# A change to a kernel

A Trainium2 kernel in raw Bass. Each change is traced through the code before it is run; then its result is given, and at the end why.

## The inputs

From the reference program:

~~~python
kernel_name = 'mk_gnn_preln_d1_gnn_r8_10062d'
_drawn_inputs = setup_inputs
def setup_inputs(seed: int=0):
    np.random.seed(seed)
    _w = jnp.asarray
    def _rec_inputs():
        import jax
        import jax.numpy as jnp
        _gk = jax.random.key(seed)
        x = -0.0003713 + 1 * jax.random.normal(jax.random.fold_in(_gk, 1), (6250, 256), jnp.float32)
        _s = jax.random.randint(jax.random.fold_in(_gk, 2), (50000,), 0, 6250, jnp.int32)
        _d = jax.random.randint(jax.random.fold_in(_gk, 3), (50000,), 0, 6250, jnp.int32)
        _loop = jnp.arange(6250, dtype=jnp.int32)
        src = jnp.concatenate([_s, _d, _loop])
        dst = jnp.concatenate([_d, _s, _loop])
        _o = jnp.argsort(dst, stable=True)
        src = src[_o]
        dst = dst[_o]
        edge_attr_96 = -4.21973e-05 + 0.999841 * jax.random.normal(jax.random.fold_in(_gk, 12), (106250, 96), jnp.float32)
        return (x, src, dst, edge_attr_96)
    x, src, dst, edge_attr_96 = _rec_inputs()
    def _L0_gnn_setup():
        import jax, jax.numpy as jnp
        import numpy as np
        N_NODES = 6250
        N_EDGES = 100000
        EDGE_F = 96
        NODE_F = 256
        GLOB_F = 64
        HIDDEN = 1024
        N_GRAPHS = 8
        MLP_IN = NODE_F + 3 * EDGE_F + GLOB_F
        key = jax.random.key(seed)
        ks = jax.random.split(key, 9)
        x = jax.random.normal(ks[0], (N_NODES, NODE_F), dtype=jnp.float32)
        edge_attr = jax.random.normal(ks[1], (N_EDGES, EDGE_F), dtype=jnp.float32)
        u = jax.random.normal(ks[2], (N_GRAPHS, GLOB_F), dtype=jnp.float32)
        W1 = jax.random.normal(ks[3], (MLP_IN, HIDDEN), dtype=jnp.float32) * (1.0 / np.sqrt(MLP_IN))
        b1 = jax.random.normal(ks[4], (HIDDEN,), dtype=jnp.float32) * 0.01
        W2 = jax.random.normal(ks[5], (HIDDEN, NODE_F), dtype=jnp.float32) * (1.0 / np.sqrt(HIDDEN))
        b2 = jax.random.normal(ks[6], (NODE_F,), dtype=jnp.float32) * 0.01
        edge_index = jax.random.randint(ks[7], (2, N_EDGES), 0, N_NODES, dtype=jnp.int64 if jax.config.jax_enable_x64 else jnp.int32)
        batch = jnp.sort(jax.random.randint(ks[8], (N_NODES,), 0, N_GRAPHS, dtype=jnp.int32))
        return {'x': x, 'edge_attr': edge_attr, 'u': u, 'W1': W1, 'b1': b1, 'W2': W2, 'b2': b2, 'edge_index': edge_index, 'batch': batch}
    _L0_gnn_all = _L0_gnn_setup()
    _L0_gnn_in = {k: v for k, v in _L0_gnn_all.items() if k in ('u', 'W1', 'b1', 'W2', 'b2')}
    del _L0_gnn_all
    return {'x': x, 'src': src, 'dst': dst, 'edge_attr_96': edge_attr_96, 'L0_gnn_u': _L0_gnn_in['u'], 'L0_gnn_W1': _L0_gnn_in['W1'], 'L0_gnn_b1': _L0_gnn_in['b1'], 'L0_gnn_W2': _L0_gnn_in['W2'], 'L0_gnn_b2': _L0_gnn_in['b2']}
def setup_inputs(seed=0):
    import zlib
    import numpy as np
    out = dict(_drawn_inputs(seed))
    spreads = {}
    factors = {'L0_gnn_b1': 8.0, 'L0_gnn_b2': 8.0}
    for name, (base, spread) in spreads.items():
        noise = np.random.default_rng([zlib.crc32(name.encode()), seed]).standard_normal(out[name].shape)
        drawn = base * np.exp(spread * noise) if base else spread * noise
        out[name] = jnp.asarray(drawn.astype(out[name].dtype))
    for name, factor in factors.items():
        out[name] = (out[name] * factor).astype(out[name].dtype)
    return out
~~~

## The kernel

This version passes the check below. Parts that the changes do not touch are left out, as marked.

~~~python
import itertools
import concourse.bass as bass
from concourse import mybir
P = 128
def gnn_block(nc, x, dst, edge, u, W1, b1, W2, b2, out):
    f32, f32r, i32, bf16 = mybir.dt.float32, mybir.dt.float32r, mybir.dt.int32, mybir.dt.bfloat16
    ALU, ACT, AX = mybir.AluOpType, mybir.ActivationFunctionType, mybir.AxisListType
    N, D = x.shape
    NE, F = edge.shape
    G = u.shape[1]
    H = W1.shape[1]
    HC = H // P
    K = D + 3 * F
    assert K + G == W1.shape[0]
    KC = K // P
    KR = K - KC * P
    CAT = KC * P + 3 * KR
    FMAX = 3.3895e38
    EPS = 1e-5
    PER = -(-N // P)
# ... lines 21 to 25 left out
    assert len(LOW) == len(CAP) == PER
    BATCHES = [[(4, 5)], [(6, 7)], [(8, 9)], [(10, 11), (44,)], [(12, 13), (45,)], [(14, 15), (46,)], [(16, 17), (47,)], [(18, 19), (48,)],
               [(20, 21), (42, 43)], [(22, 23), (40, 41)], [(24, 25), (38, 39)], [(26, 27), (36, 37)], [(28, 29), (34, 35)],
               [(30, 31), (32, 33)], [(0, 1)], [(2, 3)]]
    NB = len(BATCHES)
    NCH = NB * HC
    groups, tiles = [], []
    g_of, t_of = [], []
    for b, gs in enumerate(BATCHES):
# ... lines 35 to 37 left out
        for g in gs:
            lo, hi = LOW[g[0]], CAP[g[0]]
            assert all(LOW[i] == lo and CAP[i] == hi for i in g) and list(g) == list(range(g[0], g[0] + len(g)))
# ... lines 41 to 43 left out
    assert sorted(tiles) == list(range(PER)) and len(tiles) == PER
    NG = len(groups)
    assert all(len(gs) <= 2 for gs in BATCHES)
    ELL, ES = 56, 26
    assert all(n * (k1 + k2) <= ELL and n * k2 <= ES for _, n, k1, k2, _, _ in groups)
    assert all(groups[g + 2][1] * groups[g + 2][3] + groups[g][1] * groups[g][2] <= ELL for g in range(NG - 2))
    MASKED = 4
# ... lines 51 to 57 stand in the diff
        return k + (2 if b == 1 else 0)
    def before_in_place(b, at):
        older = [c for c in range(b) if place(c, 0) <= at < place(c, width(c))]
        return t_of[older[-1]][at - place(older[-1], 0)] if older else None
    SC = 850
    SR = NE // SC
# ... lines 64 to 69 stand in the diff
    LOOKS = -(-(PER + 1) // 8)
    def part(r):
        first, last = 8 * r, min(8 * r + 7, PER)
        def margin(q):
            return 80 if q <= 8 else 116 if q <= 24 else 152
        lo = max(0, MEAN * first + STEP // 2 - margin(first))
        return lo, MEAN * last + STEP // 2 + margin(last) - lo
    assert max(sum(part(r)) for r in range(LOOKS)) <= WIN
    ROW = 250
    NROW = NE // ROW
    assert NROW * ROW == NE
    def sbuf(name, shape, dt=f32):
        return nc.alloc_sbuf_tensor(name, shape, dt)
    w1h, w1l = sbuf("w1h", [P, KC, H], f32r), sbuf("w1l", [P, KC, H], f32r)
    w1r = sbuf("w1r", [3 * KR, H], f32r)
    w2h, w2l = sbuf("w2h", [P, HC, D], f32r), sbuf("w2l", [P, HC, D], f32r)
    b1e = sbuf("b1e", [P, HC])
    b2b = sbuf("b2b", [P, D])
    inh = [sbuf(f"inh{i}", [P, KC, 4 * P], f32r) for i in range(2)]
    inl = [sbuf(f"inl{i}", [P, KC, 4 * P], f32r) for i in range(2)]
    inr = [sbuf(f"inr{i}", [3 * KR, 4 * P], f32r) for i in range(2)]
    hff = sbuf("hff", [P, 2 * 4 * P])
    hf = [hff[:, i * 4 * P:(i + 1) * 4 * P] for i in range(2)]
    hh = [sbuf(f"hh{i}", [P, 4 * P], f32r) for i in range(3)]
    hl = [sbuf(f"hl{i}", [P, 4 * P], f32r) for i in range(3)]
    cat = sbuf("cat", [P, 4, CAT])
    xr = sbuf("xr", [P, XS, 4, D])
# ... lines 97 to 104 left out
    ident = sbuf("ident", [P, P])
    xsum, nmean, xsq = (sbuf(n, [P, 2, 4]) for n in ("xsum", "nmean", "xsq"))
    xjunk = sbuf("xjunk", [P, 2, D], bf16)
# ... lines 108 to 112 left out
    catf = cat[:, :, :].rearrange("p k c -> p (k c)")
    xrf = xr[:, :, :, :].rearrange("p s k d -> p (s k d)")
    sd = es[0][:, 0:SC + 1].bitcast(i32)
# ... lines 116 to 120 left out
    raw1 = [t.rearrange("p (c h) -> p c h", h=H) for t in (ell[1][:, 0:2 * H], ell[0][:, second_runs:second_runs + 2 * H])]
# ... lines 122 to 127 left out
    assert WIN + 8 <= min(4 * CAT - 1216, second_runs)
# ... lines 129 to 131 left out
    brow = catf[0:SR, 1088:1088 + P]
    tail = sbuf("tail", [WIN // STEP, STEP], i32)
# ... lines 134 to 137 left out
    ones_b, ones_f = sbuf("ones_b", [SR, 1], bf16), sbuf("ones_f", [P, 1])
# ... lines 139 to 144 left out
    wiota = ident
# ... lines 146 to 148 left out
    assert N + 2 * ROW <= SLOT
    def psum(name, shape):
        return nc.alloc_psum_tensor(name, shape, f32)
    l1ps = [psum(f"l1ps{i}", [P, 4 * P]) for i in range(2)]
    yps = [psum(f"yps{i}", [P, 2 * D]) for i in range(4)]
    tps, tpr = psum("tps", [P, 4 * P]), psum("tpr", [P, 4 * P])
    S = nc.alloc_semaphore
    consts, seam_free = S("consts"), S("seam_free")
    sd_in, seam_in, dstp_in, w1a_in, w1b_in, w1r_in, w2_in, c_in, win_in = (S(n) for n in
        ("sd_in", "seam_in", "dstp_in", "w1a_in", "w1b_in", "w1r_in", "w2_in", "c_in", "win_in"))
    coarse, counted, row_ready = S("coarse"), S("counted"), S("row_ready")
    thr_ready, widened, needles, looked = S("thr_ready"), S("widened"), S("needles"), S("looked")
    w_hi, bias_ps, bias_set = S("w_hi"), S("bias_ps"), S("bias_set")
    warm_up, ident_ready, low_ps, low_out = (S(n) for n in ("warm_up", "ident_ready", "low_ps", "low_out"))
    idx_ready, mask_ready, bad_ready, bad_ps, bad_step, flag_ready = (S(n) for n in
        ("idx_ready", "mask_ready", "bad_ready", "bad_ps", "bad_step", "flag_ready"))
    dve_step, dve_turn, mb_step, t1_step = S("dve_step"), S("dve_turn"), S("mb_step"), S("t1_step")
    x_in = [S(f"x_in{i}") for i in range(XS)]
    stored = [S(f"stored{i}") for i in range(XS)]
    run1_in, run2_in = ([S(f"{n}{i}") for i in range(2)] for n in ("run1_in", "run2_in"))
    masked, run2_used, tree_done = S("masked"), S("run2_used"), S("tree_done")
    stat_step, std_ready, ln_done = S("stat_step"), S("std_ready"), S("ln_done")
    h_done, outs_done, over_done, trans_done = S("h_done"), S("outs_done"), S("over_done"), S("trans_done")
# ... lines 172 to 177 stand in the diff
    gsum = nc.dram_tensor("gsum", [N, F], f32, kind="Internal").ap()
    gmax = nc.dram_tensor("gmax", [N, F], f32, kind="Internal").ap()
    gcnt = nc.dram_tensor("gcnt", [N, 1], f32, kind="Internal").ap()
    dst_row = dst.rearrange("(r c) -> r c", c=ROW)
    dst_sd = dst.rearrange("(r c) -> r c", c=SC)
    XUSES = [[b for b in range(NB) if b % XS == i] for i in range(XS)]
    def xs_count(b):
        return 16 * sum(width(c) for c in range(b + 1) if c % XS == b % XS)
# ... lines 186 to 189 left out
        return ell[g % 2][:, (ELL - n * k1) * F:ELL * F]
    def run2(g):
        _, n, _, k2, _, _ = groups[g]
        return ell[g % 2][:, 0:n * k2 * F]
    def short(g):
        _, _, k1, k2, _, _ = groups[g]
        return k2 <= k1
# ... lines 197 to 203 stand in the diff
    LOWS += [(raw1r[0:3 * KR, a:a + 4 * P], w1r[:, a:a + 4 * P], w1r[KR:2 * KR, a:a + 4 * P], slice(KR, 2 * KR), 3) for a in (0, 4 * P)]
    LOWS += [(raw2[:, c:c + 2, :], w2h[:, c:c + 2, :], w2l[:, c:c + 2, :], slice(0, P), 4) for c in range(0, HC, 2)]
    W1A_LOWS, W1_LOWS = 4, 8
    def low_bank(i):
        return (l1ps[0], l1ps[1], yps[1], yps[2])[i % 4]
    EARLY = 8
    assert max(BATCHES[0][0] + BATCHES[1][0]) < EARLY and min(BATCHES[0][0] + BATCHES[1][0]) >= MASKED
    assert width(0) == width(1) == 2 and len(groups) > 2 and g_of[1] == [1]
# ... lines 212 to 229 stand in the diff
            sp.dma_start(w1u, W1[K:K + G, :]).then_inc(c_in, 16)
            sp.dma_start(u0[:, :], u[0:1, :].rearrange("a g -> g a"), allow_slow_non_contiguous=True).then_inc(c_in, 16)
            sp.dma_start(b1c[:, :], b1.rearrange("(c p) -> p c", p=P), allow_slow_non_contiguous=True).then_inc(c_in, 16)
            sp.dma_start(b2b[:, :], b2.rearrange("(a d) -> a d", a=1).broadcast_to([P, D])).then_inc(c_in, 16)
            sp.wait_ge(flag_ready, 1)
            general = sp.value_load(flag[0:1, 0:1], min_val=0, max_val=1)
            with sp.If(general > 0):
                sp.wait_ge(bias_ps, 1)
                for p, gout in enumerate((gsum, gmax)):
                    with sp.Fori(0, NROW) as r:
                        sp.wait_ge(g_used, r + (p * NROW + 1))
                        sp.dma_start(gdst, dst_row[bass.ds(r, 1), :]).then_inc(g_in, 16)
                        sp.dma_start(eT[0:F, :], edge[bass.ds(r * ROW, ROW), :].rearrange("e f -> f e"), allow_slow_non_contiguous=True).then_inc(g_in, 16)
                    sp.wait_ge(g_done, p + 1)
                    sp.dma_start(gout.rearrange("n f -> f n"), nodeT[0:F, :], allow_slow_non_contiguous=True).then_inc(g_out, 16)
                    if p == 0:
                        sp.dma_start(gcnt.rearrange("n a -> a n"), nodeT[F:F + 1, :], allow_slow_non_contiguous=True).then_inc(g_out, 16)
                    sp.wait_ge(g_out, 32 + p * 16)
        @block.gpsimd
        def _(pool):
# ... lines 250 to 254 left out
            pool.memset(sd[:, SC:SC + 1], N).then_inc(seam_free, 1)
# ... lines 256 to 272 left out
            pool.wait_ge(dstp_in, 32)
            pool.indirect_dma_start(out=dw[:, :], out_offset=None, in_=dstp,
                                    in_offset=bass.IndirectOffsetOnAxis(ap=rowi[:, 0:1], axis=0)).then_inc(win_in, 16)
            def gather_x(b, ks_):
                if b >= XS and ks_[0] == 0:
                    pool.wait_ge(stored[b % XS], xs_count(b - XS))
                for k in ks_:
                    i = tiles[t_of[b][k]]
                    pool.indirect_dma_start(out=xr[:, b % XS, k, :], out_offset=None, in_=x,
                                            in_offset=bass.IndirectOffsetOnAxis(ap=nid[:, i:i + 1], axis=0)).then_inc(x_in[b % XS], 16)
# ... lines 283 to 291 left out
                    pool.wait_ge(tree_done, g - 1)
                gather_runs(g, idx2, run2(g), groups[g][3], run2_in)
            def gather_run1(g):
                if g >= 2:
                    pool.wait_ge(tree_done, g - 1)
                gather_runs(g, idx1, run1(g), groups[g][2], run1_in)
# ... lines 298 to 304 stand in the diff
            pool.wait_ge(idx_ready, 3)
            gather_run2(0)
            gather_run1(0)
            gather_x(0, list(range(width(0))))
            pool.wait_ge(flag_ready, 1)
            general = pool.value_load(flag[0:1, 0:1], min_val=0, max_val=1)
# ... lines 311 to 323 left out
            gather_x(1, list(range(width(1))))
            for s in range(-1, NB + 1):
                if s >= 0 and s + 2 < NB:
                    if s == 0:
                        pool.wait_ge(low_ps, len(LOWS))
                    gather_x(s + 2, list(range(width(s + 2))))
                for i, g in enumerate(g_of[s + 1] if s + 1 < NB else []):
# ... lines 331 to 340 left out
                if s + 1 >= NB:
                    scatter(s - 1)
            for i in range(XS):
                pool.wait_ge(stored[i], xs_count(XUSES[i][-1]))
        @block.scalar
        def _(act):
            act.wait_ge(consts, 2)
# ... lines 348 to 353 stand in the diff
            act.wait_ge(widened, 2)
            for r in reversed(range(LOOKS)):
                if r + 2 < LOOKS:
                    act.wait_ge(looked, LOOKS - r - 2)
                end = sum(part(r))
                act.activation(dwf[r % 2][:, end:end + 8], thr[:, 8 * r:8 * r + 8], ACT.Copy).then_inc(needles, 1)
            def low_parts(a, z):
                for i in range(a, z):
                    _, _, low, rows, _ = LOWS[i]
                    act.wait_ge(low_ps, i + 1)
                    ps = low_bank(i)[rows, :]
                    act.activation(low, ps if len(low.shape) == 2 else ps.rearrange("p (c d) -> p c d", d=D), ACT.Copy).then_inc(low_out, 1)
            stat = itertools.count(1)
            def sums(b):
                p, n = b % 2, width(b)
                act.wait_ge(x_in[b % XS], xs_count(b))
                if b == 0:
                    act.wait_ge(consts, 3)
                for k in range(n):
                    i = next(stat)
                    act.wait_ge(stat_step, max(i - 2, 0))
                    act.activation(xjunk[:, i % 2, :], xr[:, b % XS, k, :], ACT.Copy, accum_out=xsum[:, p, k:k + 1]).then_inc(stat_step, 1)
                i = next(stat)
                act.wait_ge(stat_step, i - 1)
                act.activation(nmean[:, p, 0:n], xsum[:, p, 0:n], ACT.Copy, scale=-1.0 / D).then_inc(stat_step, 1)
            def squares(b):
                p, n = b % 2, width(b)
                for k in range(n):
                    i = next(stat)
                    act.wait_ge(stat_step, i - 1 if k == 0 else i - 2)
                    act.activation(xjunk[:, i % 2, :], xr[:, b % XS, k, :], ACT.Square, bias=nmean[:, p, k:k + 1], accum_out=xsq[:, p, k:k + 1]).then_inc(stat_step, 1)
                act.wait_ge(stat_step, i)
                act.activation(sd_[:, p, 0:n], xsq[:, p, 0:n], ACT.Sqrt, bias=epst[:, 0:1], scale=1.0 / D).then_inc(std_ready, 1)
            def mask(g, piece=0, pieces=1):
# ... lines 388 to 396 left out
                for at in range(n * k2 * piece // pieces, n * k2 * (piece + 1) // pieces):
                    j, e = at // k2, at % k2
                    last = act.activation(es[g % 2][:, at * F:(at + 1) * F], run2(g)[:, at * F:(at + 1) * F], ACT.Copy, scale=mk[:, a + j, e:e + 1])
                if piece == pieces - 1:
                    last.then_inc(masked, 1)
            def relu(C):
                cols = width(C // HC) * P
# ... lines 404 to 412 stand in the diff
                if k == 0:
                    act.wait_ge(ln_done, b + 1)
                    if b == 0:
                        act.wait_ge(bias_ps, 1)
                    if b >= 2:
                        act.wait_ge(xb_done, b if b > 2 else 1)
                if old is not None:
                    act.wait_ge(trans_done, old + 1)
                act.activation(cat[:, at, 0:D], xr[:, b % XS, k, :], ACT.Relu, bias=off[:, b % 2, k:k + 1], scale=rs[:, b % 2, k:k + 1]).then_inc(h_done, 1)
            def means(g):
                a, n, _, _, k, t = groups[g]
                act.wait_ge(tree_done, g + 1)
                for j in range(n):
                    c, sc = cat[:, k + j, :], rc[:, a + j:a + j + 1]
                    act.activation(c[:, D + 2 * F:KC * P], c[:, D:D + F - KR], ACT.Copy, scale=sc)
                    act.activation(c[:, KC * P:CAT].rearrange("p (r k) -> p r k", k=KR), c[:, None, D + F - KR:D + F].broadcast_to([P, 3, KR]),
                                   ACT.Copy, scale=sc).then_inc(outs_done, 1)
            def in_hi(b, k):
                act.wait_ge(trans_done, t_of[b][k] + 1)
# ... lines 432 to 437 stand in the diff
                act.activation(inr[b % 2][:, 0:n * P], tpr[0:3 * KR, 0:n * P], ACT.Copy).then_inc(rem_hi, 1)
            def groups_in(b):
                return g_of[b] if b < NB else []
            def in_high(b, k):
                if b < NB and k < width(b):
# ... lines 443 to 453 stand in the diff
            act.wait_ge(w2_in, 16)
            act.activation(w2h[:, :, :], raw2, ACT.Copy).then_inc(w_hi, 1)
            low_parts(4, 8)
            sums(0)
            low_parts(8, 10)
            squares(0)
# ... lines 460 to 468 stand in the diff
            squares(1)
            relu(1)
            relu(2)
            mask(2, 0, 3)
            relu(3)
            mask(2, 1, 3)
# ... lines 475 to 481 left out
            in_high(1, 0)
            in_high(1, 1)
# ... lines 484 to 487 left out
            for s in range(1, NB):
                b = s + 1
                n, gs, ahead = width(b) if b < NB else 0, groups_in(b), groups_in(b + 1)
                for m in range(HC):
# ... lines 492 to 500 left out
                    for k in range(n):
                        if trans_at(b, k) == m - 1:
                            in_high(b, k)
                    if m == 6 and len(gs) > 1:
                        means(gs[1])
                    relu(s * HC + m)
                    if m == 2 and n:
                        means(gs[0])
                    if m == 7:
                        for k in range(n):
                            if trans_at(b, k) == m:
                                in_high(b, k)
# ... lines 513 to 525 left out
        def _(pe):
            pe.wait_ge(consts, 1)
            pe.wait_ge(coarse, 1)
            for r in range(SPR):
                last = pe.matmul(tps[:, 0:1], gcmp[:, r, :], ones_b[:, :], start=(r == 0), stop=(r == SPR - 1))
            last.then_inc(counted, 1)
            pe.wait_ge(ident_ready, 2)
            def lows(i):
                raw, high, _, rows, ready = LOWS[i]
                n = raw.shape[0]
                pe.wait_ge(w_hi, ready)
                if i >= 4:
                    pe.wait_ge(low_out, i - 3)
                pe.matmul(low_bank(i)[0:n, :], ident[0:n, 0:n], raw, start=True, stop=False)
# ... lines 540 to 542 left out
            pe.wait_ge(bad_ready, 1)
            pe.matmul(yps[3][0:1, 0:2], ones_f[:, :], bad[:, :], start=True, stop=True).then_inc(bad_ps, 1)
            for i in range(W1_LOWS, W1_LOWS + 2):
                lows(i)
            pe.wait_ge(c_in, 64)
            for m in range(HC):
                last = pe.matmul(yps[0][:, m:m + 1], w1u[:, ks(m)], u0[:, :], start=True, stop=True)
# ... lines 550 to 564 stand in the diff
                pe.transpose(tpr[0:3 * KR, ks(k)], cat[:, place(b, k), KC * P:CAT], ident[:, :]).then_inc(trans_done, 1)
            def layer1(C):
                b, m = C // HC, C % HC
                cols = width(b) * P
                if m == 0:
# ... lines 570 to 586 stand in the diff
                if m == 0:
                    if b >= 2:
                        pe.wait_ge(evac_done, evac_count(b - 2))
# ... lines 590 to 606 stand in the diff
                s, m = C // HC, C % HC
                if C and m == 0:
                    layer2(C - 2)
                layer1(C)
                if C >= 2 and m:
                    layer2(C - 2)
# ... lines 613 to 620 stand in the diff
            step = itertools.count(1)
            V.sem_inc(g_used, 1)
            dve.wait_ge(consts, 1)
            dve.wait_ge(sd_in, 16)
            V.tensor_tensor(out=gcmp, in0=brow[:, None, :].broadcast_to([SR, SPR, P]),
                            in1=sd[0:SR, 0:SC].rearrange("p (r c) -> p r c", c=STEP)[:, :, 0:1].broadcast_to([SR, SPR, P]), op=ALU.is_gt).then_inc(coarse, 1)
            dve.wait_ge(consts, 2)
            V.tensor_scalar(out=lim[:, :], in0=pid[:, :], scalar1=float(P - 1), scalar2=float(TWICE), op0=ALU.is_equal, op1=ALU.mult).then_inc(dve_step, 1)
            dve.wait_ge(dve_step, next(step))
            V.tensor_scalar(out=thr[:, :], in0=thr[:, :], scalar1=lim[:, 0:1], scalar2=None, op0=ALU.subtract).then_inc(thr_ready, 1)
            V.tensor_scalar(out=ident[:, :], in0=wiota[:, :], scalar1=pid[:, 0:1], scalar2=None, op0=ALU.is_equal).then_inc(ident_ready, 1)
            dve.wait_ge(counted, 1)
            V.tensor_scalar(out=rowi[:, :], in0=tps[:, 0:1], scalar1=-1.0, scalar2=0.0, op0=ALU.add, op1=ALU.max).then_inc(row_ready, 1)
            V.tensor_scalar(out=rowf[:, :], in0=tps[:, 0:1], scalar1=-1.0, scalar2=0.0, op0=ALU.add, op1=ALU.max).then_inc(dve_step, 1)
            dve.wait_ge(dve_step, next(step))
            V.tensor_scalar(out=wstart[:, :], in0=rowf[:, :], scalar1=float(STEP), scalar2=None, op0=ALU.mult)
            dve.wait_ge(consts, 3)
            V.tensor_tensor(out=t1[:, :], in0=lowrow[:, :], in1=caprow[:, :], op=ALU.subtract).then_inc(t1_step, 1)
            V.tensor_scalar(out=last1[:, :], in0=lowrow[:, :], scalar1=-1.0, scalar2=float(NE), op0=ALU.mult, op1=ALU.add)
            V.memset(badw[:, 1:4, :], 0.0)
            dve.wait_ge(t1_step, 1)
            V.tensor_scalar(out=last2[:, :], in0=t1[:, :], scalar1=float(NE), scalar2=None, op0=ALU.add)
            dve.wait_ge(seam_in, 16)
            V.tensor_tensor(out=sbad[0:SR, :], in0=sd[0:SR, 0:SC], in1=sd[0:SR, 1:SC + 1], op=ALU.is_gt).then_inc(dve_step, 1)
            dve.wait_ge(dve_step, next(step))
            V.tensor_reduce(out=bad[0:SR, 1:2], in_=sbad[0:SR, :], axis=AX.X, op=ALU.max)
# ... lines 647 to 654 left out
            V.tensor_tensor(out=eloc[:, :], in0=found[:, 0:PER + 1], in1=lorow[:, 0:PER + 1], op=ALU.add).then_inc(dve_step, 1)
            dve.wait_ge(dve_step, next(step))
            V.tensor_tensor(out=dg[:, :], in0=eloc[:, 1:PER + 1], in1=eloc[:, 0:PER], op=ALU.subtract).then_inc(dve_step, 1)
            V.scalar_tensor_tensor(out=key[:, :], in0=eloc[:, 0:PER], scalar=64.0, in1=trow[:, :], op0=ALU.mult, op1=ALU.add)
# ... lines 659 to 661 left out
            V.scalar_tensor_tensor(out=key[:, :], in0=dg[:, :], scalar=-2048.0 * 64.0, in1=key[:, :], op0=ALU.mult, op1=ALU.add).then_inc(dve_step, 1)
            V.tensor_scalar(out=basep[:, :], in0=thr[:, 0:1], scalar1=0.0, scalar2=None, op0=ALU.add)
# ... lines 664 to 670 left out
            def indices(i):
# ... lines 672 to 677 left out
                V.tensor_scalar(out=nid[:, i], in0=ti_[:, i], scalar1=basep[:, 0:1], scalar2=None, op0=ALU.add).then_inc(idx_ready, 1)
                V.tensor_scalar(out=ba[:, i], in0=bi_[:, i], scalar1=wstart[:, 0:1], scalar2=None, op0=ALU.add)
                V.tensor_scalar(out=dg[:, i], in0=di_[:, i], scalar1=-1.0, scalar2=127.0, op0=ALU.mult, op1=ALU.add).then_inc(dve_step, 1)
                dve.wait_ge(dve_step, next(step))
                V.tensor_tensor(out=ef[:, i], in0=ba[:, i], in1=dg[:, i], op=ALU.add).then_inc(dve_step, 1)
                V.tensor_tensor(out=idx1[:, i], in0=ba[:, i], in1=last1[:, i], op=ALU.min).then_inc(idx_ready, 1)
                dve.wait_ge(dve_step, next(step))
                V.tensor_tensor(out=s2[:, i], in0=ef[:, i], in1=t1[:, i], op=ALU.add).then_inc(dve_step, 1)
# ... lines 686 to 689 left out
                V.tensor_tensor(out=t1[:, i], in0=ba[:, i], in1=lowrow[:, i], op=ALU.add).then_inc(dve_step, 1)
# ... lines 691 to 697 left out
            V.tensor_tensor(out=t1[:, early], in0=t1[:, early], in1=s2[:, early], op=ALU.subtract).then_inc(dve_step, 1)
# ... lines 699 to 704 left out
            V.tensor_tensor(out=t1[:, late], in0=t1[:, late], in1=s2[:, late], op=ALU.subtract).then_inc(dve_step, 1)
# ... lines 706 to 719 left out
            V.tensor_copy(bad[0:1, :], yps[3][0:1, 0:2]).then_inc(dve_step, 1)
            dve.wait_ge(dve_step, next(step))
            V.tensor_tensor(out=bad[0:1, 0:1], in0=bad[0:1, 0:1], in1=bad[0:1, 1:2], op=ALU.add).then_inc(dve_step, 1)
# ... lines 723 to 753 left out
            def tree_head(g):
# ... lines 755 to 761 left out
                for lo in range(0, k1, k2):
# ... lines 763 to 765 left out
                    V.tensor_tensor(out=slots(s, n, k2, 0, w), in0=slots(s, n, k2, 0, w), in1=slots(run1(g), n, k1, lo, lo + w), op=ALU.add).then_inc(dve_step, 1)
# ... lines 767 to 778 left out
            def tree_mid(g):
                _, n, k1, k2, _, _ = groups[g]
                (runs, k), (others, w) = longer(g), ((run2(g), k2) if short(g) else (run1(g), k1))
                first = V.tensor_tensor(out=slots(runs, n, k, 0, w), in0=slots(runs, n, k, 0, w), in1=slots(others, n, w, 0, w), op=ALU.max)
                if short(g):
                    first.then_inc(run2_used, 1)
                halve(None, es[g % 2], n, k2, k2, ALU.add).then_inc(dve_step, 1)
                dve.wait_ge(dve_step, next(step))
            sizes = {}
            def tree_level(g):
                a, n, k1, k2, k, t = groups[g]
                b = next(c for c in range(NB) if g in g_of[c])
                runs, per = longer(g)
                mx, sm = sizes.get(g, (per, k2 - k2 // 2))
                if mx == 2 or sm == 2:
                    for j in range(n):
                        o = before_in_place(b, k + j)
                        if o is not None:
                            dve.wait_ge(trans_done, o + 1)
                if sm > 1:
                    last = halve(cat[:, k:k + n, D:D + F] if sm == 2 else None, es[g % 2], n, k2, sm, ALU.add)
                    sm -= sm // 2
                if mx > 1:
                    last = halve(cat[:, k:k + n, D + F:D + 2 * F] if mx == 2 else None, runs, n, per, mx, ALU.max)
                    mx -= mx // 2
                sizes[g] = mx, sm
                if mx > 1 or sm > 1:
                    last.then_inc(dve_step, 1)
                    dve.wait_ge(dve_step, next(step))
                    return True
                last.then_inc(tree_done, 1)
                return False
            def tree_tail(g):
                a, n, k1, k2, k, t = groups[g]
                while tree_level(g):
                    pass
                with dve.If(general > 0):
# ... lines 816 to 819 left out
                    for j in range(n):
                        c, st = cat[:, k + j, :], gst[:, j, :]
                        V.tensor_copy(c[:, D:D + F], st[:, 0:F])
# ... lines 823 to 827 left out
                        V.tensor_scalar(out=c[:, D + F:D + 2 * F], in0=st[:, F:2 * F], scalar1=r2[:, 0, 0:1], scalar2=None, op0=ALU.mult)
                        V.tensor_scalar(out=c[:, D + 2 * F:KC * P], in0=st[:, 0:F - KR], scalar1=r2[:, 0, 2:3], scalar2=None, op0=ALU.mult)
                        V.tensor_scalar(out=c[:, KC * P:CAT].rearrange("p (r k) -> p r k", k=KR), in0=st[:, None, F - KR:F].broadcast_to([P, 3, KR]),
# ... lines 831 to 834 left out
            def scales(b):
                p, n = b % 2, width(b)
                dve.wait_ge(std_ready, b + 1)
                V.tensor_scalar(out=ve[:, p, 0:n], in0=xsq[:, p, 0:n], scalar1=1.0 / D, scalar2=EPS, op0=ALU.mult, op1=ALU.add)
# ... lines 839 to 844 left out
                V.scalar_tensor_tensor(out=rs[:, p, 0:n], in0=r2[:, p, 0:n], scalar=1.5, in1=r0[:, p, 0:n], op0=ALU.add, op1=ALU.mult).then_inc(dve_step, 1)
                dve.wait_ge(dve_step, next(step))
                V.tensor_tensor(out=off[:, p, 0:n], in0=nmean[:, p, 0:n], in1=rs[:, p, 0:n], op=ALU.mult).then_inc(ln_done, 1)
            def lo(C):
                cols = width(C // HC) * P
                dve.wait_ge(hi_done, C + 1)
                if C >= 3:
                    dve.wait_ge(l2_done, C - 2)
                V.tensor_tensor(out=hl[C % 3][:, 0:cols], in0=hf[C % 2][:, 0:cols], in1=hh[C % 3][:, 0:cols], op=ALU.subtract).then_inc(lo_done, 1)
# ... lines 854 to 859 stand in the diff
                V.tensor_tensor(out=inr[b % 2][2 * KR:3 * KR, 0:n * P], in0=tpr[2 * KR:3 * KR, 0:n * P], in1=inr[b % 2][2 * KR:3 * KR, 0:n * P], op=ALU.subtract).then_inc(rem_lo, 1)
            def residual(b):
                n = width(b)
                dve.wait_ge(h_done, t_of[b][-1] + 1)
                for j in range(0, n, 2):
                    w = min(2, n - j)
                    last = V.tensor_tensor(out=xr[:, b % XS, j:j + w, :], in0=xr[:, b % XS, j:j + w, :], in1=cat[:, place(b, j):place(b, j + w), 0:D], op=ALU.add)
                last.then_inc(dve_step, 1)
                dve.wait_ge(dve_step, next(step))
                for j in range(0, n, 2):
                    w = min(2, n - j)
                    last = V.tensor_tensor(out=xr[:, b % XS, j:j + w, :], in0=xr[:, b % XS, j:j + w, :], in1=b2b[:, None, :].broadcast_to([P, w, D]), op=ALU.add)
                last.then_inc(xb_done, 1)
            def output(b):
                n = width(b)
                dve.wait_ge(l2_done, (b + 1) * HC)
                dve.wait_ge(xb_done, b + 1)
                for j in range(0, n, 2):
# ... lines 878 to 883 stand in the diff
                    if k == width(b) - 1:
                        rem_in_lo(b)
            overlap(late).then_inc(mask_ready, 1)
            tree_head(0)
            V.sem_inc(warm_up, 1)
# ... lines 889 to 898 stand in the diff
            lo(1)
            tree_level(1)
            lo(2)
            tree_level(1)
            tree_level(1)
            lo(3)
# ... lines 905 to 910 left out
            in_low(1, 0)
            in_low(1, 1)
# ... lines 913 to 915 left out
            V.tensor_tensor(out=oidx[:, :], in0=oidx[:, :], in1=nid[:, :], op=ALU.add)
            def light_masks():
# ... lines 918 to 920 left out
                V.tensor_scalar(out=mb[:, :, :], in0=mk[:, 0:MASKED, :], scalar1=2.0, scalar2=-1.0, op0=ALU.mult, op1=ALU.add).then_inc(mb_step, 1)
                dve.wait_ge(mb_step, 4)
                V.tensor_scalar(out=mb[:, :, :], in0=mb[:, :, :], scalar1=FMAX, scalar2=None, op0=ALU.mult)
            for s in range(1, NB + 1):
                b = s + 1
                n, gs = (width(b), g_of[b]) if b < NB else (0, [])
                for m in range(HC):
                    if m == 0 and s >= 2:
                        for k in range(width(s) if s < NB else 0):
                            if trans_at(s, k) == HC - 1:
                                in_low(s, k)
                    if HC <= s * HC + m - 1 < NCH:
                        lo(s * HC + m - 1)
# ... lines 934 to 937 left out
                    if s == 1 and m == 1:
                        scales(2)
                    if m == 1 and n:
                        tree_tail(gs[0])
                    if s == 1 and m == 3:
                        residual(1)
# ... lines 944 to 950 stand in the diff
                        tree_mid(gs[1])
                    for k in range(n):
                        if trans_at(b, k) == m - 1:
                            in_low(b, k)
                    if m == 4 and len(gs) > 1:
                        tree_tail(gs[1])
                    if m == 6 and n:
                        residual(b)
                    if m == 7:
                        if s + 2 < NB:
                            scales(s + 2)
                            tree_head(g_of[s + 2][0])
_INS = ["x", "dst", "edge_attr_96", "L0_gnn_u", "L0_gnn_W1", "L0_gnn_b1", "L0_gnn_W2", "L0_gnn_b2"]
# ... lines 964 to 979 left out
~~~

## The check

Each version is built for the chip and then run in the instruction-level simulator with its race detector on. The run must end, and the outputs must be finite and agree with the reference within bounds. A version can fail by a data race, a semaphore race, a deadlock, NaN or inf, wrong values, a read of memory that it has not written, or a refusal by the build. The simulator fills memory that was never written with NaN and refuses most reads of bytes that still belong to an earlier tile.

## Change 1, to the kernel above

~~~diff
--- before.py
+++ after.py
@@ -51,7 +51,7 @@
     assert all(k2 <= k1 or a < MASKED for a, _, k1, k2, _, _ in groups)
     KM = max(k2 for _, _, _, k2, _, _ in groups)
     XS = 4
-    WARM = 24
+    WARM = 8
     def width(b):
         return len(t_of[b])
     def place(b, k):
@@ -64,6 +64,7 @@
     STEP = 85
     SPR = SC // STEP
     NS = NE // STEP
+    assert KC == 4 and D == 2 * P
     assert SR * SC == NE and SR <= P and SPR * STEP == SC and NS * STEP == NE
     WIN = 13 * STEP
     MEAN = NE // N
@@ -172,6 +173,7 @@
     hiT_done, loT_done, rem_hi, rem_lo = S("hiT_done"), S("loT_done"), S("rem_hi"), S("rem_lo")
     l1_done, hi_done, lo_done, l2_done = S("l1_done"), S("hi_done"), S("lo_done"), S("l2_done")
     xb_done, evac_done = S("xb_done"), S("evac_done")
+    xt_done, xhi_done, xlo_done, last_done = S("xt_done"), S("xhi_done"), S("xlo_done"), S("last_done")
     g_in, g_used, g_upd, g_done, g_out, gt_in, gt_used = (S(n) for n in
         ("g_in", "g_used", "g_upd", "g_done", "g_out", "gt_in", "gt_used"))
     dstp = nc.dram_tensor("dstp", [NS + WIN // STEP, STEP], i32, kind="Internal").ap()
@@ -197,7 +199,10 @@
     def evac_count(b, bank=1):
         return sum((width(c) + 1) // 2 for c in range(b)) + min(bank + 1, (width(b) + 1) // 2)
     def ybank(b, j):
-        return yps[b % 2 * 2 + j // 2]
+        return yps[b % 2 * 2 + (j if b == NB - 1 else j // 2)]
+    def yplace(b, j):
+        at = 0 if b == NB - 1 else j % 2 * D
+        return ybank(b, j)[:, at:at + D]
     def ks(j):
         return slice(j * P, (j + 1) * P)
     LOWS = [(raw1[c // 2][:, c % 2, a:a + 4 * P], w1h[:, c, a:a + 4 * P], w1l[:, c, a:a + 4 * P], slice(0, P), 1 + c // 2) for c in range(KC) for a in (0, 4 * P)]
@@ -212,18 +217,25 @@
     def trans_at(b, k):
         return HC - 2 if b == 1 else ((4, 6), (3, 5, 7), (3, 4, 6, 7))[width(b) - 2][k]
     def trans_bank(b, k):
-        return yps[2 + b] if b < 2 and k == 1 else tps
+        return yps[2 + b] if (b, k) in ((0, 0), (1, 1)) else tps
+    def xfirst(c):
+        return tps[:, c * 2 * P:(c + 1) * 2 * P]
+    XFIRST = 4
+    assert all(width(b) == 2 for b in (0, 1, 2, NB - 1))
+    def l1bank(C):
+        return (l1ps[0], l1ps[1], yps[1], yps[3])[C] if C < XFIRST else l1ps[C % 2]
     with nc.Block() as block:
         @block.sync
         def _(sp):
             sp.dma_start(sd[0:SR, 0:SC], dst_sd).then_inc(sd_in, 16)
             sp.wait_ge(seam_free, 2)
-            sp.dma_start(dstp[0:NS, :], dst.rearrange("(r c) -> r c", c=STEP)).then_inc(dstp_in, 16)
             sp.dma_start(dstp[NS:NS + WIN // STEP, :], tail[:, :]).then_inc(dstp_in, 16)
+            sp.wait_ge(sd_in, 16)
+            sp.dma_start(dstp[0:NS, :].rearrange("(r s) c -> r (s c)", s=SPR), sd[0:SR, 0:SC]).then_inc(dstp_in, 16)
+            sp.dma_start(raw1[0], W1[0:2 * P, :].rearrange("(c p) h -> p c h", p=P)).then_inc(w1a_in, 16)
             sp.dma_start(sd[0:SR - 1, SC:SC + 1], dst_sd[1:SR, 0:1], allow_slow_non_contiguous=True).then_inc(seam_in, 16)
             sp.wait_ge(win_in, 16)
-            for c in range(0, KC, 2):
-                sp.dma_start(raw1[c // 2], W1[c * P:(c + 2) * P, :].rearrange("(c p) h -> p c h", p=P)).then_inc((w1a_in, w1b_in)[c // 2], 16)
+            sp.dma_start(raw1[1], W1[2 * P:4 * P, :].rearrange("(c p) h -> p c h", p=P)).then_inc(w1b_in, 16)
             for r in range(3):
                 sp.dma_start(raw1r[r * KR:(r + 1) * KR, :], W1[KC * P:K, :]).then_inc(w1r_in, 16)
             sp.dma_start(raw2, W2.rearrange("(c p) d -> p c d", p=P)).then_inc(w2_in, 16)
@@ -298,7 +310,7 @@
             def scatter(b):
                 for k, t in enumerate(t_of[b]):
                     i = tiles[t]
-                    pool.wait_ge(evac_done, evac_count(b, k // 2))
+                    pool.wait_ge(evac_done, evac_count(b, k // 2) if b < NB - 1 else evac_count(b - 1) + k + 1)
                     pool.indirect_dma_start(out=out, out_offset=bass.IndirectOffsetOnAxis(ap=oidx[:, i:i + 1], axis=0),
                                             in_=xr[:, b % XS, k, :], in_offset=None,
                                             bounds_check=N - 1, oob_is_err=False).then_inc(stored[b % XS], 16)
@@ -348,6 +360,8 @@
             act.activation(warm[:, 0:1], pid[:, :], ACT.Sqrt)
             act.wait_ge(ident_ready, 1)
             act.activation(negid[:, :], ident[:, :], ACT.Copy, scale=-1.0).then_inc(ident_ready, 1)
+            act.wait_ge(w1a_in, 16)
+            act.activation(w1h[:, 0:2, :], raw1[0], ACT.Copy).then_inc(w_hi, 1)
             act.wait_ge(thr_ready, 1)
             act.wait_ge(win_in, 16)
             act.activation(dwf[0][:, 0:WIN], dw[:, :], ACT.Copy).then_inc(widened, 1)
@@ -404,9 +418,9 @@
                 m = C % HC
                 act.wait_ge(l1_done, C + 1)
                 act.wait_ge(lo_done, max(C - 1, 0))
-                act.activation(hf[C % 2][:, 0:cols], l1ps[C % 2][:, 0:cols], ACT.Relu, bias=b1e[:, m:m + 1])
+                act.activation(hf[C % 2][:, 0:cols], l1bank(C)[:, 0:cols], ACT.Relu, bias=b1e[:, m:m + 1])
                 act.wait_ge(l2_done, max(C - 2, 0))
-                act.activation(hh[C % 3][:, 0:cols], l1ps[C % 2][:, 0:cols], ACT.Relu, bias=b1e[:, m:m + 1]).then_inc(hi_done, 1)
+                act.activation(hh[C % 3][:, 0:cols], l1bank(C)[:, 0:cols], ACT.Relu, bias=b1e[:, m:m + 1]).then_inc(hi_done, 1)
             def norm(b, k):
                 at = place(b, k)
                 old = before_in_place(b, at)
@@ -432,6 +446,12 @@
                 if k == 0 and b >= 2:
                     act.wait_ge(l1_done, (b - 1) * HC)
                 act.activation(inh[b % 2][:, :, ks(k)], trans_bank(b, k)[:, :].rearrange("p (c n) -> p c n", n=P), ACT.Copy).then_inc(hiT_done, 1)
+            def x_in_hi():
+                act.wait_ge(xt_done, 1)
+                act.activation(inh[0][:, 0:2, 0:2 * P], tps[:, :].rearrange("p (c n) -> p c n", c=2), ACT.Copy).then_inc(xhi_done, 1)
+            def edges_in_hi(k):
+                act.wait_ge(trans_done, k + 1)
+                act.activation(inh[0][:, 2:4, ks(k)], trans_bank(0, k)[:, 2 * P:4 * P].rearrange("p (c n) -> p c n", n=P), ACT.Copy).then_inc(hiT_done, 1)
             def rem_in_hi(b):
                 n = width(b)
                 act.wait_ge(trans_done, t_of[b][-1] + 1)
@@ -443,11 +463,9 @@
                     in_hi(b, k)
                     if k == width(b) - 1:
                         rem_in_hi(b)
-            act.wait_ge(w1a_in, 16)
-            act.activation(w1h[:, 0:2, :], raw1[0], ACT.Copy).then_inc(w_hi, 1)
+            low_parts(0, 2)
             act.wait_ge(w1b_in, 16)
             act.activation(w1h[:, 2:4, :], raw1[1], ACT.Copy).then_inc(w_hi, 1)
-            low_parts(0, 2)
             act.wait_ge(w1r_in, 48)
             act.activation(w1r[:, :], raw1r[0:3 * KR, :], ACT.Copy).then_inc(w_hi, 1)
             low_parts(2, 4)
@@ -460,9 +478,11 @@
             low_parts(10, len(LOWS))
             norm(0, 0)
             norm(0, 1)
+            x_in_hi()
             means(0)
-            in_high(0, 0)
-            in_high(0, 1)
+            edges_in_hi(0)
+            edges_in_hi(1)
+            rem_in_hi(0)
             sums(1)
             act.wait_ge(bias_set, 1)
             relu(0)
@@ -550,15 +570,32 @@
             last.then_inc(bias_ps, 1)
             for i in range(W1_LOWS + 2, len(LOWS)):
                 lows(i)
+            def x_transposes():
+                for k in range(2):
+                    pe.wait_ge(h_done, k + 1)
+                    for c in range(2):
+                        last = pe.transpose(xfirst(c)[:, ks(k)], cat[:, place(0, k), ks(c)], ident[:, :])
+                last.then_inc(xt_done, 1)
+            def x_products():
+                cols = width(0) * P
+                pe.wait_ge(xhi_done, 1)
+                for m in range(XFIRST):
+                    for wt in (w1h, w1l):
+                        for c in range(2):
+                            pe.matmul(l1bank(m)[:, 0:cols], wt[:, c, ks(m)], inh[0][:, c, 0:cols], start=(c == 0 and wt is w1h), stop=False, skip_group_check=True)
+                pe.wait_ge(xlo_done, 1)
+                for m in range(XFIRST):
+                    for c in range(2):
+                        pe.matmul(l1bank(m)[:, 0:cols], w1h[:, c, ks(m)], inl[0][:, c, 0:cols], start=False, stop=False, skip_group_check=True)
             def transposes(b, k):
                 t = t_of[b][k]
                 g = next(g for g in g_of[b] if groups[g][5] <= t < groups[g][5] + groups[g][1])
                 pe.wait_ge(over_done, g + 1)
                 pe.wait_ge(h_done, t + 1)
                 pe.wait_ge(outs_done, t + 1)
-                if t >= 2 or trans_bank(b, k) is tps and t:
+                if t >= 2:
                     pe.wait_ge(loT_done, t if trans_bank(b, k) is tps else t_of[b][0])
-                for c in range(KC):
+                for c in range(0 if b else 2, KC):
                     pe.transpose(trans_bank(b, k)[:, ks(c)], cat[:, place(b, k), ks(c)], ident[:, :])
                 if k == 0 and b:
                     pe.wait_ge(rem_lo, b)
@@ -570,17 +607,18 @@
                     pe.wait_ge(hiT_done, t_of[b][-1] + 1)
                 if C >= 2:
                     pe.wait_ge(hi_done, C - 1)
-                ps = l1ps[C % 2][:, 0:cols]
+                ps = l1bank(C)[:, 0:cols]
+                parts = range(2 if C < XFIRST else 0, KC)
                 for wt in (w1h, w1l):
-                    for c in range(KC):
-                        pe.matmul(ps, wt[:, c, ks(m)], inh[b % 2][:, c, 0:cols], start=(c == 0 and wt is w1h), stop=False)
+                    for c in parts:
+                        pe.matmul(ps, wt[:, c, ks(m)], inh[b % 2][:, c, 0:cols], start=(c == 0 and wt is w1h), stop=False, skip_group_check=C < XFIRST)
                 if m == 0:
                     pe.wait_ge(loT_done, t_of[b][-1] + 1)
-                for c in range(KC):
-                    pe.matmul(ps, w1h[:, c, ks(m)], inl[b % 2][:, c, 0:cols], start=False, stop=False)
+                for c in parts:
+                    pe.matmul(ps, w1h[:, c, ks(m)], inl[b % 2][:, c, 0:cols], start=False, stop=False, skip_group_check=C < XFIRST)
                 if m == 0:
                     pe.wait_ge(rem_lo, b + 1)
-                pe.matmul(ps, w1r[:, ks(m)], inr[b % 2][:, 0:cols], start=False, stop=True).then_inc(l1_done, 1)
+                pe.matmul(ps, w1r[:, ks(m)], inr[b % 2][:, 0:cols], start=False, stop=True, skip_group_check=C < XFIRST).then_inc(l1_done, 1)
             def layer2(C):
                 b, m = C // HC, C % HC
                 n = width(b)
@@ -590,17 +628,19 @@
                 pe.wait_ge(hi_done, C + 1)
                 for j in range(n):
                     for wt in (w2h, w2l):
-                        pe.matmul(ybank(b, j)[:, j % 2 * D:(j % 2 + 1) * D], hh[C % 3][:, ks(j)], wt[:, m, :],
-                                  start=(m == 0 and j % 2 == 0 and wt is w2h), stop=False, skip_group_check=True)
+                        pe.matmul(yplace(b, j), hh[C % 3][:, ks(j)], wt[:, m, :],
+                                  start=(m == 0 and (j % 2 == 0 or b == NB - 1) and wt is w2h), stop=False, skip_group_check=True)
                 pe.wait_ge(lo_done, C + 1)
                 for j in range(n):
-                    last = pe.matmul(ybank(b, j)[:, j % 2 * D:(j % 2 + 1) * D], hl[C % 3][:, ks(j)], w2h[:, m, :],
+                    last = pe.matmul(yplace(b, j), hl[C % 3][:, ks(j)], w2h[:, m, :],
                                      start=False, stop=(m == HC - 1), skip_group_check=True)
                 last.then_inc(l2_done, 1)
             pe.wait_ge(warm_up, 1)
             for _ in range(WARM):
                 pe.matmul(yps[3][:, 0:2 * P], w1h[:, 0, 0:P], w1h[:, 1, 0:2 * P], start=True, stop=True)
             pe.wait_ge(low_out, len(LOWS))
+            x_transposes()
+            x_products()
             transposes(0, 0)
             transposes(0, 1)
             for C in range(NCH):
@@ -613,8 +653,17 @@
                 for k in range(width(s + 1) if s + 1 < NB else 0):
                     if trans_at(s + 1, k) == m:
                         transposes(s + 1, k)
-            for C in range(NCH - 2, NCH):
-                layer2(C)
+            def last_layer2(C):
+                pe.wait_ge(hi_done, C + 1)
+                for j in range(width(NB - 1)):
+                    y = yplace(NB - 1, j)
+                    for wt in (w2h, w2l):
+                        pe.matmul(y, hh[C % 3][:, ks(j)], wt[:, HC - 1, :], start=False, stop=False, skip_group_check=True)
+                    if j == 0:
+                        pe.wait_ge(lo_done, C + 1)
+                    pe.matmul(y, hl[C % 3][:, ks(j)], w2h[:, HC - 1, :], start=False, stop=True, skip_group_check=True).then_inc(last_done, 1)
+            layer2(NCH - 2)
+            last_layer2(NCH - 1)
         @block.vector
         def _(dve):
             V = dve
@@ -854,6 +903,12 @@
             def in_lo(b, k):
                 dve.wait_ge(hiT_done, t_of[b][k] + 1)
                 V.tensor_tensor(out=inl[b % 2][:, :, ks(k)], in0=trans_bank(b, k)[:, :].rearrange("p (c n) -> p c n", n=P), in1=inh[b % 2][:, :, ks(k)], op=ALU.subtract).then_inc(loT_done, 1)
+            def x_in_lo():
+                dve.wait_ge(xhi_done, 1)
+                V.tensor_tensor(out=inl[0][:, 0:2, 0:2 * P], in0=tps[:, :].rearrange("p (c n) -> p c n", c=2), in1=inh[0][:, 0:2, 0:2 * P], op=ALU.subtract).then_inc(xlo_done, 1)
+            def edges_in_lo(k):
+                dve.wait_ge(hiT_done, k + 1)
+                V.tensor_tensor(out=inl[0][:, 2:4, ks(k)], in0=trans_bank(0, k)[:, 2 * P:4 * P].rearrange("p (c n) -> p c n", n=P), in1=inh[0][:, 2:4, ks(k)], op=ALU.subtract).then_inc(loT_done, 1)
             def rem_in_lo(b):
                 n = width(b)
                 dve.wait_ge(rem_hi, b + 1)
@@ -878,6 +933,12 @@
                     w = min(2, n - j)
                     V.tensor_tensor(out=xr[:, b % XS, j:j + w, :], in0=ybank(b, j)[:, 0:w * D].rearrange("p (j d) -> p j d", d=D),
                                     in1=xr[:, b % XS, j:j + w, :], op=ALU.add).then_inc(evac_done, 1)
+            def last_output():
+                b = NB - 1
+                dve.wait_ge(xb_done, b + 1)
+                for j in range(width(b)):
+                    dve.wait_ge(last_done, j + 1)
+                    V.tensor_tensor(out=xr[:, b % XS, j, :], in0=yplace(b, j), in1=xr[:, b % XS, j, :], op=ALU.add).then_inc(evac_done, 1)
             def in_low(b, k):
                 if b < NB and k < width(b):
                     in_lo(b, k)
@@ -889,10 +950,13 @@
             tree_mid(0)
             scales(0)
             dve.wait_ge(bias_ps, 1)
+            tree_level(0)
+            x_in_lo()
             tree_tail(0)
             V.tensor_tensor(out=b1e[:, :], in0=yps[0][:, 0:HC], in1=b1c[:, :], op=ALU.add).then_inc(bias_set, 1)
-            in_low(0, 0)
-            in_low(0, 1)
+            edges_in_lo(0)
+            edges_in_lo(1)
+            rem_in_lo(0)
             tree_head(1)
             lo(0)
             tree_mid(1)
@@ -944,7 +1008,10 @@
                     if s == 9 and m == 5:
                         light_masks()
                     if m == 2:
-                        output(s - 1)
+                        if s < NB:
+                            output(s - 1)
+                        else:
+                            last_output()
                         if len(gs) > 1:
                             tree_head(gs[1])
                     if m == 3 and len(gs) > 1:
~~~

### Trace

1. Hunks in order.
- WARM 24 to 8; an assert on KC and D; semaphores xt_done, xhi_done, xlo_done, last_done.
- ybank/yplace: batch 15 uses yps[2] and yps[3], columns 0:D.
- trans_bank: (0,0) goes to yps[2], (0,1) to tps, (1,1) stays yps[3]; xfirst is halves of tps; l1bank(0..3) is l1ps0, l1ps1, yps1, yps3.
- SP: dstp is filled from sd after sd_in; the raw1[0] load moves ahead of the win_in wait.
- Pool scatter: new evac_done count for batch 15.
- ACT: w1h[:, 0:2] copy moves early; relu reads l1bank; x_in_hi, edges_in_hi; low_parts(0, 2) moves up.
- PE: x_transposes, x_products, shortened transposes and layer1, yplace, last_layer2.
- DVE: x_in_lo, edges_in_lo, last_output, an extra tree_level(0).

2. Asserts and shapes. K = 256 + 288 = 544, KC = 4, KR = 32. Batches 0, 1, 2 and 15 have two tiles each. NE = 106250, SR = 125, SPR = 10, NS = 1250. The rearranged dstp is [125, 850] int32, equal to `sd[0:SR, 0:SC]`. All hold.

3. SP order. The DMA out of sd waits `sd_in, 16`. The seam DMA writes column SC, which the copy does not read. When is es[0], under sd, next written? By `tree_head(0)` on DVE, after `dve.wait_ge(win_in, 16)`; that window DMA follows `pool.wait_ge(dstp_in, 32)`, the full count of both dstp DMAs. The read is finished by then. raw1[0] is `ell[1][:, 0:2 * H]`, now loaded before win_in. The assert `WIN + 8 <= min(4 * CAT - 1216, second_runs)` points to windows in cat and below second_runs of ell[0], not ell[1]; the lines that place dw, dwf and gcmp are left out.

4. w_hi counts. The ACT order stays w1h[0:2], w1h[2:4], w1r, w2h, so values 1 to 4 match the `ready` fields of LOWS. low_parts(0, 2) needs low_ps 1 and 2, which need only w_hi 1 and ident_ready 2, both raised earlier on ACT. The early `w1a_in` wait depends on seam_free and sd_in, neither of which needs ACT. No cycle forms.

5. tps in x_transposes. After `pe.wait_ge(low_out, len(LOWS))` PE writes tps once h_done is 1 and 2. The earlier DVE reads of `tps[:, 0:1]` precede scales(0), whose ln_done gates norm, whose h_done gates PE. Layout: xfirst(c)[:, ks(k)] is column c·256 + k·128, matching the "p (c n)" view with c=2 into `inh[0][:, 0:2, 0:2 * P]`. ACT reads after xt_done, DVE after xhi_done, so the two readers do not overlap in the bank.

6. tps reuse by transposes(0, 1). The old wait on loT_done for t = 1 is gone. Is DVE's read of tps finished? x_products holds `pe.wait_ge(xlo_done, 1)`, and it precedes both transposes; xlo_done is raised by that read itself. Tile 0 now goes to yps[2], so the dropped wait protects nothing. yps[2] was last read by low_parts, covered by low_out. Next tps write is transposes(1, 0), t = 2, waiting loT_done 2, raised by edges_in_lo(1). Closed.

7. Waits around the new start. DVE: scales(0), bias_ps, tree_level(0), x_in_lo (xhi_done), tree_tail(0). ACT: norm, norm, x_in_hi (xt_done), means(0) (tree_done 1). PE: h_done, xhi_done, xlo_done, then over_done and outs_done. norm needs ln_done 1 and bias_ps, both available before x_in_lo. The chain runs norm, transposes, x_in_hi, x_in_lo, tree_tail, means, transposes(0, k), with no back edge. The `sizes` dict carries the extra level; if it ended the tree, tree_tail would reach `last.then_inc(tree_done, 1)` with no `last` assigned. Group 0's k1 and k2 are left out; with about 17 edges a node the max side has several levels, and group 1 is stepped the same way.

8. Accumulation in x_products. Four different banks, each opened by `start=(c == 0 and wt is w1h)`. In layer1 for C < 4, parts is 2, 3, so start is never set and the sums continue. The Trainium skill, "PSUM — Partial Sum Buffer", says a first matmul clears bits only in its own bank, and a 4-byte transpose elsewhere does not touch these. Between, PE writes yps[2], tps and tpr only. layer2(0) runs at C = 2 into yps[0], layer2(1) at C = 3 likewise; batch 0 has width 2, so j // 2 = 0 and yps[1] is untouched. Earlier users: l1ps0, l1ps1, yps1 read by low_parts under low_out; yps[3] written by the warm matmuls before it on PE, and read by DVE's `tensor_copy(bad...)`, which precedes the dve_step chain and scales(0), hence h_done.

9. Later reuse of these banks. layer1(4) writes l1ps0 after `hi_done, 3`, past relu(0); layer1(5) writes l1ps1 after hi_done 4. transposes(1, 1) writes yps[3] at m = 6, after layer1(6) waited `hi_done, 5`, past relu(3), whose second read raises hi_done 4. The first read in relu precedes it on ACT's in-order queue. yps[1] is next used by a batch of even index and width above 2: batch 4, far later. Batch 1's layer2 writes yps[2], after loT_done waits in layer1(0) that cover edges_in_lo(0). The tpr lines keep their waits.

10. Last batch. b = 15, b % 2 = 1: j = 0 in yps[2], j = 1 in yps[3], each started at m = 0. Earlier owner is batch 13, width 4, using both; `evac_done, evac_count(13)` with bank=1 adds min(2, 2) = 2, covering both reads. layer2(120..126) give m = 0..6, last_layer2(127) gives m = 7 with three products per j. l2_done now ends at 127. Does anything wait for 128? lo(127) waits 125, relu(127) waits 125, output(14) waits 120, and output(15) is replaced at s = NB. The tail of ACT is left out. In last_output, j = 0 reads yps[2] while PE writes yps[3], a different bank. lo(127) runs at s = 16, m = 0, before last_output at m = 2, so lo_done 128 arrives.

11. Scatter of batch 15. evac_count(14) = sum over batches 0..13 plus min(2, 1) = all through batch 14, call it E. last_output raises E + 1 and E + 2, and k = 0, 1 wait exactly those. All increments come from DVE in order.

12. inh[0] and inl[0] writes: chunks 0:2 from the x path, 2:4 from the edge path, columns 0:256, disjoint and all written before the reads under hiT_done 2 and loT_done 2. hiT_done and loT_done still gain one per tile. residual(0) and later cat overwrites wait trans_done or h_done; trans_done follows x_transposes on PE.

13. No fault follows from the printed lines. The riskiest printed access is the write of tps by transposes(0, 1) after its wait was dropped, closed by `pe.wait_ge(xlo_done, 1)`. The open risk is the early raw1[0] load against aliases of ell[1] defined in lines left out. The forecast is a pass.

Verdict before the run: it passes the check (chance of passing: 70 in 100).

### Result

The version passed the check. It also gave the right result on a Trainium2 chip.

## Why change 1 passed

A near version failed with a data race:

~~~text
PsumBankConflict: PSUM bank conflict (core 0): DVE READ(tps) and the earlier Activation READ(tps) both use PSUM bank 6, partitions 0-31, and nothing orders them: the earlier instruction is Activation instruction #38 and engine DVE is only synchronized with Activation instructions through #37.
Prior Instruction I-1596 : ACT Activation wait:S[xt_done]>=1 out=[dt.float32r@inh0_set+128:[[2048, 128], [512, 2], [1, 128]]] in=[dt.float32@tps_set+256:[[512, 128], [1, 256]], 0, 1, 0] func=ActivationFunctionType.Copy  update:S[xhi_done]++1
[cut]
~~~

From that version to this one (the hunks that bear on the fault; one other is left out):

~~~diff
--- before.py
+++ after.py
@@ -219,6 +219,6 @@
     def trans_bank(b, k):
         return yps[2 + b] if (b, k) in ((0, 0), (1, 1)) else tps
-    def xhalf(k):
-        return tps[:, k * D:(k + 1) * D]
+    def xfirst(c):
+        return tps[:, c * 2 * P:(c + 1) * 2 * P]
     XFIRST = 4
     assert all(width(b) == 2 for b in (0, 1, 2, NB - 1))
@@ -447,7 +447,7 @@
                     act.wait_ge(l1_done, (b - 1) * HC)
                 act.activation(inh[b % 2][:, :, ks(k)], trans_bank(b, k)[:, :].rearrange("p (c n) -> p c n", n=P), ACT.Copy).then_inc(hiT_done, 1)
-            def x_in_hi(k):
+            def x_in_hi():
                 act.wait_ge(xt_done, 1)
-                act.activation(inh[0][:, 0:2, ks(k)], xhalf(k).rearrange("p (c n) -> p c n", n=P), ACT.Copy).then_inc(xhi_done, 1)
+                act.activation(inh[0][:, 0:2, 0:2 * P], tps[:, :].rearrange("p (c n) -> p c n", c=2), ACT.Copy).then_inc(xhi_done, 1)
             def edges_in_hi(k):
                 act.wait_ge(trans_done, k + 1)
@@ -479,6 +479,5 @@
             norm(0, 0)
             norm(0, 1)
-            x_in_hi(0)
-            x_in_hi(1)
+            x_in_hi()
             means(0)
             edges_in_hi(0)
@@ -905,7 +904,7 @@
                 dve.wait_ge(hiT_done, t_of[b][k] + 1)
                 V.tensor_tensor(out=inl[b % 2][:, :, ks(k)], in0=trans_bank(b, k)[:, :].rearrange("p (c n) -> p c n", n=P), in1=inh[b % 2][:, :, ks(k)], op=ALU.subtract).then_inc(loT_done, 1)
-            def x_in_lo(k):
-                dve.wait_ge(xhi_done, k + 1)
-                V.tensor_tensor(out=inl[0][:, 0:2, ks(k)], in0=xhalf(k).rearrange("p (c n) -> p c n", n=P), in1=inh[0][:, 0:2, ks(k)], op=ALU.subtract).then_inc(xlo_done, 1)
+            def x_in_lo():
+                dve.wait_ge(xhi_done, 1)
+                V.tensor_tensor(out=inl[0][:, 0:2, 0:2 * P], in0=tps[:, :].rearrange("p (c n) -> p c n", c=2), in1=inh[0][:, 0:2, 0:2 * P], op=ALU.subtract).then_inc(xlo_done, 1)
             def edges_in_lo(k):
                 dve.wait_ge(hiT_done, k + 1)
@@ -953,6 +952,5 @@
             dve.wait_ge(bias_ps, 1)
             tree_level(0)
-            x_in_lo(0)
-            x_in_lo(1)
+            x_in_lo()
             tree_tail(0)
             V.tensor_tensor(out=b1e[:, :], in0=yps[0][:, 0:HC], in1=b1c[:, :], op=ALU.add).then_inc(bias_set, 1)
~~~

The exposed place is `tps`: one PSUM bank of 512 fp32 columns, which ACT and DVE both read after `x_transposes`. The Trainium skill, "PSUM — Partial Sum Buffer", states the rule: two engines on one bank and quadrant collide, reads against reads and disjoint columns included. The message applies the same rule.

Here `x_in_hi` reads all of `tps[:, :]` in one activation, the only increment of `xhi_done`. `x_in_lo` begins with `dve.wait_ge(xhi_done, 1)`, so ACT has finished with the bank before DVE starts. The `xfirst` layout lets one instruction cover both tiles.

The near version split both reads by `xhalf(k)` and waited `dve.wait_ge(xhi_done, k + 1)`. For k = 0 the wait is met by `x_in_hi(0)` alone, so DVE can read columns 0:256 while `x_in_hi(1)` reads 256:512. I-1596 is `x_in_hi(1)`: input `tps_set+256`, output `inh0_set+128`, update of `xhi_done`. The DVE instruction is not printed. It is likely `x_in_lo(0)`, with #37 likely `x_in_hi(0)`. No chip run of the near version is shown; the skill page reports an error status and wrong data for such pairs.

The per-tile wait in `edges_in_lo` holds because its two tiles sit in different banks, `yps[2]` and `tps`.

The trace in hindsight. Step 5 decided it: "ACT reads after xt_done, DVE after xhi_done".

Step 6 is false in "The old wait on loT_done for t = 1 is gone", repeated in step 13 as "after its wait was dropped". Tile (0, 1) used `yps[2]` before, so `trans_bank(b, k) is tps and t` was false and no such wait ran. The closing line, `pe.wait_ge(xlo_done, 1)`, stands.

Step 4 is false in "need only w_hi 1 and ident_ready 2": PE first waits `consts, 1` and `coarse, 1`.

Steps 3, 4, 7 and 10 rested on left-out lines. The result settles those doubts for these inputs: no alias race on the early `raw1[0]` load, no tree ended by the extra `tree_level(0)`, no hang on `l2_done` 128.

To carry over. When ACT and DVE both read a PSUM tile and the reads are split by tile or column range, check that the second engine's wait covers every read the first engine makes of that bank and quadrant, unless waits order that read after the second engine's. A per-piece count is enough where the pieces lie in different banks or quadrants, or where the first engine's next read of the bank waits, directly or through another engine, for the second engine's read.
